# Linear attention, then two windowed-attention transformer layers with gated feed-forward

A Trainium2 kernel in raw Bass, and a series of changes to it. Each change is traced through the code, then its result is given.

The kernel runs sixteen sequences as two interleaved streams: `whole_program` gives ScalarE, VectorE and GpSimd each a first round, a loop from 1 to `ROUNDS`, and a closing round. Each sequence passes through layer norm, linear attention, and two layers of windowed attention with a GELU-gated feed-forward part. TensorE writes eight PSUM banks that `banks_of` assigns to steps, and each `take` waits for the signals that `RELEASED` lists for the bank's previous user. ScalarE, VectorE and GpSimd read and transform tiles in SBUF, and the sync queue loads and stores the sequences. After the setup block, order between engines comes from `Signal` objects, one semaphore per stream, whose thresholds `Signal.at` computes from the round, the step's order and the declared number of increments per step.

## The inputs

The reference program's inputs, by name, type and shape:

~~~text
L0_attn_x: float32 [16, 512, 128]
L0_attn_Wq: float32 [128, 128]
L0_attn_Wk: float32 [128, 128]
L0_attn_Wv: float32 [128, 128]
L0_attn_Wo: float32 [128, 128]
L0_ffn_wqkv: float32 [2, 128, 1536]
L0_ffn_q_scale: float32 [2, 64]
L0_ffn_k_scale: float32 [2, 64]
L0_ffn_wo: float32 [2, 512, 128]
L0_ffn_ln_g: float32 [2, 128]
L0_ffn_ln_b: float32 [2, 128]
L0_ffn_w1: float32 [2, 128, 682]
L0_ffn_b1: float32 [2, 682]
L0_ffn_w2: float32 [2, 341, 128]
L0_ffn_b2: float32 [2, 128]
~~~

## The kernel

This version passes the check below. Parts that the changes do not touch are left out, as marked.

~~~python
from contextlib import ExitStack
import numpy as np
import concourse.bass as bass
from concourse import mybir
B, T, D = 16, 512, 128
P = 128
NT = T // P
STREAMS = 2
ROUNDS = B // STREAMS
LA_HEADS, LA_DH = 16, 8
GROUPS, SLOTS = 4, 4
DEPTH, HEADS, DH, WIN = 2, 8, 64, 64
INNER = HEADS * DH
PAIRS = HEADS // 2
HID = int(D * 4 * 2 / 3)
HID_CHUNKS = [(0, 128), (128, 128), (256, HID - 256)]
UNITS = NT * 2
QK_SCALE = 8.0
KPAD = 576
ODD = 256
VW = DH + 1
MASKED = -float(2.0 ** 100)
LN_EPS, DEN_EPS, NORM_EPS = 1e-5, 1e-6, 1e-12
BANKS = 8
W_SCALE = 64.0
PASSES = [(0, 0), (0, 1), (1, 0)]
CONST_COLS = {}
SETUP_ONLY = ("mask_first", "mask_later", "q_cos", "q_sin", "k_cos", "k_sin")
def _constants():
# ... lines 30 to 32 left out
    def put(name, a):
        a = np.ascontiguousarray(np.asarray(a, f).reshape(P, -1))
        CONST_COLS[name] = (sum(x.shape[1] for x in parts), a.shape[1])
        parts.append(a)
# ... lines 37 to 42 left out
    put("block", np.tile(p[:, None] // LA_DH == p[None, :] // LA_DH, (1, 2)))
    put("slot", (p[:, None] // LA_DH) % SLOTS == np.arange(SLOTS)[None, :])
    put("ones_slot", np.tile((np.arange(SLOTS)[:, None] == (np.arange(32) // LA_DH)[None, :])[None], (P, 1, 1)))
# ... lines 46 to 59 left out
    put("mask_first", np.tile(first, (1, 4)))
    put("mask_later", np.tile(later, (1, 4)))
# ... lines 62 to 73 left out
CONSTANTS = _constants()
NCONST = CONST_COLS["mask_first"][0]
NSETUP = CONSTANTS.shape[1] - NCONST
class Step:
    def __init__(self, kind, s, l=0, j=0, n=0):
        self.kind, self.s, self.l, self.j, self.n = kind, s, l, j, n
    def moved(self, by):
        return Step(self.kind, self.s, self.l, self.j, self.n + by)
SPAN = {"qkv_tile": 4.2, "yt": 0.53, "awo": 1.5, "h": 1.5, "sh": 4, "h2t": 1.5, "w1": 7.2, "w2": 3.5, "ln_in": 1.18,
        "norm_in": 2, "ln_attn": 1.5, "norm_attn": 1.5, "ln_mid": 2.55, "norm_mid": 1.4, "ln_ffn": 3,
        "norm_ffn": 1.4, "ln_out": 4.2, "norm_out": 1.4}
LAG = {"phi": 0.85, "at": 1.67, "as": 2.79, "ao": 3.3, "qkt": 1.7, "pt": 1.56, "o": 2.34, "ot": 3.09, "wo": 4.27}
ROUND = 282
PHASES = [{"before": (9.0, 16.9), "linear": (20.7, 54.4), "after": (27.2, 62.6), "qkv0": (62.7, 89.9),
           "attn0": (87.2, 142.4), "ffn0": (142.4, 187.9), "qkv1": (182.8, 229.0), "attn1": (224.7, 262.0),
           "ffn1": (266.2, 281.3)},
          {"before": (93.5, 98.8), "linear": (98.8, 148.9), "after": (145.4, 146.3), "qkv0": (148, 176.9),
           "attn0": (176.8, 214.1), "ffn0": (214.1, 229), "qkv1": (229, 281.8), "attn1": (269.5, 327.7),
           "ffn1": (335.9, 363.9)}]
BEHIND = {"tensor": {},
          "vector": {"qkv": 2.5, "s": 1.5, "o": 0.5, "w1": 2.72, "aqkv": 1.35, "qkt": 0.5, "wo": 0.5},
          "scalar": {"qkv": 1, "s": 2.5, "pt": 0.77, "ot": 0.3, "qkt": 0.5, "w1": 1, "aqkv": 0.68, "as": 0.4},
          "gpsimd": {"qkv": 3, "aqkv": 1.27, "ln_attn": 0.7, "sh": 0.74}}
HOLD = {"yt": 1.8, "aqkv": 6, "at": 1.8, "as": 3.5, "ao": 4, "awo": 5.04, "h": 2, "qkv": 6, "qkt": 2.04, "s": 6.0,
        "pt": 1.5, "o": 2, "ot": 1.8, "wo": 1.5, "sh": 2.4, "h2t": 2, "w1": 8, "w2": 3}
def one_by_one(s, l, kinds):
    out, at = [], 0.0
    for kind in kinds:
        out.append((at, Step(kind, s, l)))
        at += SPAN[kind]
    return out, at
def pipelined(s, l, kinds, count):
    out = [(j + LAG.get(kind, 0), Step(kind, s, l, j)) for kind in kinds for j in range(count)]
    return out, count + LAG.get(kinds[-1], 0)
def phase(s, name):
    if name == "before":
        return one_by_one(s, 0, ("ln_in", "norm_in", "yt"))
    if name == "linear":
        return pipelined(s, 0, ("aqkv", "phi", "at", "as", "ao"), NT)
    if name == "after":
        return one_by_one(s, 0, ("awo", "ln_attn", "norm_attn", "ln_mid", "norm_mid"))
    l = int(name[-1])
    if name.startswith("qkv"):
        before, t0 = one_by_one(s, l, ("h",))
        tiles, t1 = pipelined(s, l, ("qkv", "qkt"), NT)
        per_tile = SPAN["qkv_tile"]
        return before + [(t0 + t * per_tile, x) for t, x in tiles], t0 + (t1 + 0.5) * per_tile
    if name.startswith("attn"):
        out, _ = pipelined(s, l, ("s", "pt", "o"), UNITS)
        for kind in ("ot", "wo"):
            out += [(2 * j + 1 + LAG[kind], Step(kind, s, l, j)) for j in range(NT)]
        return out, UNITS + LAG["wo"]
    kinds = ("sh", "ln_ffn", "norm_ffn", "h2t", "w1", "w2") + (("ln_out", "norm_out") if l == DEPTH - 1 else ())
    return one_by_one(s, l, kinds)
# ... lines 128 to 143 left out
def name_of(step):
    return step.kind, step.s, step.l, step.j
def banks_of(steps, count):
    free, banks = [0.0] * BANKS, {}
    for turn in range(2):
        for time, step in steps:
            banks[name_of(step)] = []
            for _ in range(count.get(step.kind, 0)):
                b = min(range(BANKS), key=lambda b: (free[b], b))
                banks[name_of(step)].append(b)
                free[b] = time + HOLD[step.kind]
        free = [f - ROUND for f in free]
    return banks
LN_ORDER = {"ln_in": 0, "ln_attn": 1, "ln_mid": 2, "ln_ffn": 3, "ln_out": 5}
LN_ORDER.update({k.replace("ln_", "norm_"): n for k, n in LN_ORDER.items()})
def order_of(step):
    if step.kind in LN_ORDER:
        return LN_ORDER[step.kind] + (step.l if step.kind.endswith("_ffn") else 0)
    return step.l * tiles_of(step.kind) + step.j
def tiles_of(kind):
    if kind in ("s", "pt", "o"):
        return UNITS
    if kind in ("qkv", "qkt", "ot", "wo", "aqkv", "phi", "at", "as", "ao"):
        return NT
    return 1
def steps_of(kind):
    if kind in LN_ORDER:
        return 6
    return tiles_of(kind) * (DEPTH if kind in ("h", "qkv", "qkt", "s", "pt", "o", "ot", "wo", "sh", "h2t", "w1", "w2") else 1)
class Signal:
    def __init__(self, nc, ctx, name, kind, incs=1, per_inc=1, steps=None):
        self.steps = steps_of(kind) if steps is None else steps
        self.incs, self.per_inc = incs, per_inc
        self.sems = [ctx.enter_context(nc.semaphore(f"{name}_{s}")) for s in range(STREAMS)]
    def start(self):
        return self.steps * self.incs * self.per_inc
    def of(self, step):
        return self.sems[step.s]
    def at(self, i, step, k=None, back=0, order=None):
        k = self.incs if k is None else k
        order = order_of(step) if order is None else order
        fixed = (((step.n + 1) * self.steps + order - back) * self.incs + k) * self.per_inc
        return self.sems[step.s], i.times(self.start()) + fixed
class Round:
    def __init__(self, eng, i):
        self.eng, self.i, self.kept = eng, i, {}
    def times(self, by):
        if isinstance(self.i, int):
            return self.i * by
        if by not in self.kept:
            self.kept[by] = self.eng.snap(self.i * by)
        return self.kept[by]
def build(nc, x, wq, wk, wv, wo_la, wqkv, q_scale, k_scale, wo, ln_g, ln_b, w1, b1, w2, b2, consts, out):
    f32, bf16, f16 = mybir.dt.float32, mybir.dt.bfloat16, mybir.dt.float16
    ALU, ACT, AX = mybir.AluOpType, mybir.ActivationFunctionType, mybir.AxisListType
    ctx = ExitStack()
    nc.disable_value_cache = True
    with ctx:
        def sb(name, shape, dt=f32):
            return ctx.enter_context(nc.sbuf_tensor(name, shape, dt))
        const = sb("const", [P, NCONST])
        setup_const = None
        def cst(name):
            at, n = CONST_COLS[name]
            return setup_const[:, at - NCONST:at - NCONST + n] if name in SETUP_ONLY else const[:, at:at + n]
# ... lines 209 to 262 left out
        hidden = sb("hidden", [P, 3, T])
        def k_windows(of, ahead, first):
            ap = of[..., first:first + WIN]
            return bass.AP(tensor=ap.tensor, offset=ap.offset, ap=[*ap.ap[:-1], [ODD + ahead, 2], list(ap.ap[-1])])
        def turned_keys(copy, st, b, half):
            rows = slice(half * DH, (half + 1) * DH)
            return copy(k_windows(k_cols[st.s][rows, :, half, :], WIN, st.j * WIN),
                        bank[b[0]][rows, :].rearrange("p (c e n) -> p c e n", c=PAIRS, e=2))
        bank = [ctx.enter_context(nc.psum_tensor(f"bank{b}", [P, 512], f32)) for b in range(BANKS)]
        def signal(name, kind, incs=1, per_inc=1, steps=None):
            return Signal(nc, ctx, name, kind, incs, per_inc, steps)
        pe_yt = signal("pe_yt", "yt")
# ... lines 275 to 282 left out
        pe_s = signal("pe_s", "s")
        pe_pt = signal("pe_pt", "pt")
        pe_o = signal("pe_o", "o")
        pe_ot = signal("pe_ot", "ot")
        pe_wo = signal("pe_wo", "wo")
        pe_sh = signal("pe_sh", "sh")
        pe_h2t = signal("pe_h2t", "h2t")
        pe_w1 = signal("pe_w1", "w1", 6)
        pe_w2 = signal("pe_w2", "w2")
        act_yt = signal("act_yt", "yt")
        act_av = signal("act_av", "aqkv")
        act_slots = signal("act_slots", "as")
        act_aexp = signal("act_aexp", "aqkv")
        act_at = signal("act_at", "at")
        act_h = signal("act_h", "h", 2)
        act_qkv = signal("act_qkv", "qkv", 5)
        act_k = signal("act_k", "qkt")
        act_q = signal("act_q", "qkt")
        act_p = signal("act_p", "s", 4)
        act_pt = signal("act_pt", "pt")
        act_ot = signal("act_ot", "ot")
        act_h2x = signal("act_h2x", "sh")
        act_h2t = signal("act_h2t", "h2t", 2)
        act_gelu = signal("act_gelu", "w1", 3)
        dve_ln = signal("dve_ln", "ln_in", 4 + 4 + 1 + 4)
        dve_arope = signal("dve_arope", "aqkv", 2)
        dve_aphi = signal("dve_aphi", "aqkv", 2)
        dve_sm = signal("dve_sm", "as", GROUPS)
        dve_ao = signal("dve_ao", "ao", 3)
        dve_state = signal("dve_state", "ao", 2, steps=NT - 1)
        dve_xmid = signal("dve_xmid", "ln_attn", steps=1)
# ... lines 314 to 317 left out
        dve_max = signal("dve_max", "s", 2)
        dve_on = signal("dve_on", "o", 2)
        dve_h = signal("dve_h", "h", 2)
        dve_h2t = signal("dve_h2t", "h2t")
        dve_wo = signal("dve_wo", "wo")
        dve_h2 = signal("dve_h2", "sh")
        dve_u = signal("dve_u", "w1", 3)
        dve_w2 = signal("dve_w2", "w2")
        dve_out = signal("dve_out", "ln_out", steps=1)
        pool_rstd = signal("pool_rstd", "ln_in")
        pool_qexp = signal("pool_qexp", "at")
        pool_ar = signal("pool_ar", "aqkv")
        pool_rnorm = signal("pool_rnorm", "qkv", 2)
        pool_qk = signal("pool_qk", "qkv", 2)
        pool_b2 = signal("pool_b2", "sh")
        x_loaded = signal("x_loaded", "ln_in", 1, 16, steps=1)
        out_stored = signal("out_stored", "ln_out", 1, 16, steps=1)
        every = [v for v in list(locals().values()) if isinstance(v, Signal)]
        RELEASED = {
            "yt": [(act_yt, 1)], "aqkv": [(dve_arope, 2)], "at": [(act_at, 1)],
            "as": [(dve_sm, g + 1) for g in range(GROUPS)], "ao": [(dve_ao, 3)], "awo": [(dve_ln, 13)],
            "h": [(dve_h, 2)], "qkv": [(dve_rope, 4), (dve_rope, 2), (act_qkv, 5)],
            "qkt": [(dve_k, 1, act_k, 1), (act_q, 1)], "s": [(act_p, 4)], "pt": [(act_pt, 1)], "o": [(dve_on, 2)],
            "ot": [(act_ot, 1)], "wo": [(dve_wo, 1)], "sh": [(dve_h2, 1)], "h2t": [(act_h2t, 2)],
            "w1": [(act_gelu, c + 1) for c in range(3)] + [(dve_u, c + 1) for c in range(3)],
            "w2": [(dve_w2, 1)],
        }
        banks_by_name = banks_of(window("tensor"), {kind: len(of) for kind, of in RELEASED.items()})
        def plan(steps, users):
            taken, users = [], dict(users)
            for step in steps:
                mine = []
                for b, readers in zip(banks_by_name[name_of(step)], RELEASED.get(step.kind, [])):
                    mine.append((b, users.get(b, [])))
                    last = Step("norm_attn", step.s, n=step.n) if step.kind == "awo" else step
                    users[b] = [(sig, k, last) for sig, k in zip(readers[::2], readers[1::2])]
                taken.append(mine)
            return taken, users
        def one_round_on(users):
            return {b: [(sig, k, st.moved(-1)) for sig, k, st in u] for b, u in users.items()}
        def rounds_of(engine):
            body = [x for _, x in window(engine)]
            return ([x for x in body if x.n == 0],
                    body,
                    [x for x in body if x.n < 0])
# ... lines 363 to 367 left out
        last_plan, _ = plan(last_steps, before)
        def whole_program(eng, engine, run):
            first, body, last = rounds_of(engine)
            run(Round(eng, 0), first)
            with eng.Fori(1, ROUNDS) as i:
                run(Round(eng, i), body)
            run(Round(eng, ROUNDS), last)
# ... lines 375 to 379 left out
        loaded = ctx.enter_context(nc.semaphore("weights_loaded"))
        turned = ctx.enter_context(nc.semaphore("weights_turned"))
        halved = ctx.enter_context(nc.semaphore("weights_halved"))
        LOADS = 2 + 4 + DEPTH * (1 + 1 + 1 + 1 + 1 + 1 + 6 + 2 + 2)
        with nc.Block() as block:
            @block.sync
            def _(sp):
                sp.dma_start(const[:, :], consts[:, 0:NCONST]).then_inc(loaded, 16)
                sp.dma_start(setup_const, consts[:, NCONST:NCONST + NSETUP]).then_inc(loaded, 16)
                for n, w in enumerate((wq, wk, wv, wo_la)):
                    sp.dma_start(room[:, n * D:(n + 1) * D], w).then_inc(loaded, 16)
                for l in range(DEPTH):
                    sp.dma_start(whole_wqkv[l], wqkv[l]).then_inc(loaded, 16)
                    sp.dma_start(wo_sb[:, l, :, :], wo[l].rearrange("(c p) n -> p c n", p=P)).then_inc(loaded, 16)
                    sp.dma_start(whole_w1[l], w1[l]).then_inc(loaded, 16)
                    sp.dma_start(w2_sb[:, l, 0:2, :], w2[l, 0:256, :].rearrange("(c p) n -> p c n", p=P)).then_inc(loaded, 16)
                    sp.dma_start(w2_sb[0:HID - 256, l, 2, :], w2[l, 256:HID, :]).then_inc(loaded, 16)
                    sp.dma_start(b2_rows[:, l, :], b2[l:l + 1, :].to_broadcast([P, D])).then_inc(loaded, 16)
                    for half in range(2):
                        for c, (at, n) in enumerate(HID_CHUNKS):
                            sp.dma_start(b1_cols[0:n, l, half, c:c + 1],
                                         b1[l, half * HID + at:half * HID + at + n].unsqueeze(1)).then_inc(loaded, 16)
                    sp.dma_start(ln_cols[:, l, 0:1], ln_g[l].unsqueeze(1)).then_inc(loaded, 16)
                    sp.dma_start(ln_cols[:, l, 1:2], ln_b[l].unsqueeze(1)).then_inc(loaded, 16)
                    sp.dma_start(qk_scale[:, l, 0, :], q_scale[l:l + 1, :].to_broadcast([P, DH])).then_inc(loaded, 16)
                    sp.dma_start(qk_scale[:, l, 1, :], k_scale[l:l + 1, :].to_broadcast([P, DH])).then_inc(loaded, 16)
                for sig in every:
                    for sem in sig.sems:
# ... lines 408 to 417 left out
            def _(pe):
                pe.wait_ge(loaded, 16 * LOADS)
                for n in range(4):
                    mm = pe.transpose(bank[0][:, n * D:(n + 1) * D], room[:, n * D:(n + 1) * D], ident)
                mm.then_inc(turned, 1)
            @block.scalar
            def _(act):
                act.wait_ge(loaded, 16 * LOADS)
                for l in range(DEPTH):
                    for whole, halves in ((whole_wqkv[l], wqkv_sb[:, l, :, :]), (whole_w1[l], w1_sb[:, l, :, :])):
                        act.activation(halves[:, 0, :], whole, ACT.Copy, scale=W_SCALE).then_inc(halved, 1)
# ... lines 429 to 458 left out
                dve.tensor_copy(w_la[:, :], bank[0][:, 0:3 * D])
                dve.tensor_copy(wo_la_t[:, :], bank[0][:, 3 * D:4 * D])
        with nc.Block() as block:
            @block.sync
            def _(sp):
                def load(i, s, n):
                    st = Step("ln_in", s, n=n)
                    sp.wait_ge(*out_stored.at(i, st, back=1, order=0))
                    sp.dma_start(x_io[s][:, :, :], x[bass.ds(i.i * STREAMS + n * STREAMS + s, 1), :, :].rearrange(
                        "o (j p) d -> p (o j) d", p=P)).then_inc(x_loaded.of(st), 16)
                def store(i, s, n):
                    st = Step("ln_out", s, n=n)
                    sp.wait_ge(*dve_out.at(i, st, order=0))
                    sp.dma_start(out[bass.ds(i.i * STREAMS + n * STREAMS + s, 1), :, :].rearrange(
                        "o (j p) d -> p (o j) d", p=P), x_io[s][:, :, :]).then_inc(out_stored.of(st), 16)
                first = Round(sp, 0)
                load(first, 0, 0)
                load(first, 1, 0)
                store(first, 0, 0)
                with sp.Fori(1, ROUNDS) as counter:
                    i = Round(sp, counter)
                    load(i, 0, 0)
                    store(i, 1, -1)
                    load(i, 1, 0)
                    store(i, 0, 0)
                last = Round(sp, ROUNDS)
                store(last, 1, -1)
                for s in range(STREAMS):
                    sp.wait_ge(*out_stored.at(last, Step("ln_out", s, n=-1), order=0))
            @block.tensor
            def _(pe):
                def take(i, banks, use):
                    b, users = banks[use]
                    for sig, k, st in users:
                        pe.wait_ge(*sig.at(i, st, k, order=0 if sig.steps == 1 else None))
                    return bank[b]
                def yt(i, st, banks):
                    to = take(i, banks, 0)
                    pe.wait_ge(*dve_ln.at(i, Step("ln_in", st.s, n=st.n)))
                    for j in range(NT):
                        mm = pe.transpose(to[:, j * P:(j + 1) * P], y_rows[:, j, :], ident)
                    mm.then_inc(pe_yt.of(st), 1)
                def aqkv(i, st, banks):
                    to = take(i, banks, 0)
                    pe.wait_ge(*act_yt.at(i, Step("yt", st.s, n=st.n)))
                    pe.matmul(to[:, 0:3 * D], y_cols[:, st.j * P:(st.j + 1) * P], w_la[:, :],
                              start=True, stop=True).then_inc(pe_aqkv.of(st), 1)
                def at(i, st, banks):
                    to = take(i, banks, 0)
                    pe.wait_ge(*dve_aphi.at(i, Step("aqkv", st.s, 0, st.j, st.n)))
                    for w in range(2):
                        mm = pe.transpose(to[:, w * P:(w + 1) * P], la_phi[:, st.j, w * D:(w + 1) * D], ident)
                    mm.then_inc(pe_at.of(st), 1)
# ... lines 512 to 520 left out
                def out_linear(i, st, banks):
                    j, a = st.j, st.j % 2
                    to = take(i, banks, 0)
                    pe.wait_ge(*act_av.at(i, Step("aqkv", st.s, 0, j, st.n)))
                    q_tile = la_qk_cols[:, a, 0:P]
                    started = False
# ... lines 527 to 532 left out
                    if j > 0:
                        pe.wait_ge(*dve_state.at(i, st, order=j - 1))
                        pe.matmul(to[:, 0:P], la_state[st.s][:, 0:D], q_tile, start=not started, stop=False,
                                  skip_group_check=True)
                        pe.matmul(to[:, P:2 * P], la_state[st.s][:, D:2 * D], q_tile, start=False, stop=False,
                                  skip_group_check=True)
                    pe.wait_ge(*act_slots.at(i, Step("as", st.s, 0, j, st.n)))
                    for g in range(GROUPS):
                        pe.wait_ge(*dve_sm.at(i, Step("as", st.s, 0, j, st.n), g + 1))
                        for sl in range(SLOTS):
                            mm = pe.matmul(to[32 * g:32 * g + 32, 0:P], la_vslot[:, a, g * SLOTS + sl, :],
# ... lines 544 to 548 left out
                    mm.then_inc(pe_ao.of(st), 1)
                def awo(i, st, banks):
                    to = take(i, banks, 0)
                    for j in range(NT):
                        pe.wait_ge(*dve_ao.at(i, Step("ao", st.s, 0, j, st.n)))
                        mm = pe.matmul(to[:, j * D:(j + 1) * D], y_cols[:, j * P:(j + 1) * P], wo_la_t[:, :],
                                       start=True, stop=True)
                    mm.then_inc(pe_awo.of(st), 1)
                def h(i, st, banks):
# ... lines 558 to 564 left out
                    mm.then_inc(pe_h.of(st), 1)
                def qkv(i, st, banks):
                    pe.wait_ge(*act_h.at(i, Step("h", st.s, st.l, 0, st.n)))
                    for w in range(3):
                        to = take(i, banks, w)
                        for n, (x_half, w_half) in enumerate(PASSES):
                            if x_half == 1 and w == 0:
                                pe.wait_ge(*dve_h.at(i, Step("h", st.s, st.l, 0, st.n)))
                            mm = pe.matmul(to[:, :], h_cols[:, x_half, st.j * P:(st.j + 1) * P],
                                           wqkv_sb[:, st.l, w_half, w * INNER:(w + 1) * INNER],
                                           start=(n == 0), stop=(n == 2))
                        mm.then_inc(pe_qkv.of(st), 1)
                def qkt(i, st, banks):
                    a = st.j % 2
                    qkv_step = Step("qkv", st.s, st.l, st.j, st.n)
                    for n, w in enumerate((1, 0)):
                        to = take(i, banks, n)
                        pe.wait_ge(*pool_qk.at(i, qkv_step, 1 + n))
                        for c in range(PAIRS):
                            mm = pe.transpose(to[:, c * P:(c + 1) * P], qk_t[:, a, w, 0, c * P:(c + 1) * P], ident)
                        mm.then_inc(pe_qkt.of(st), 1)
                def scores(i, st, banks):
# ... lines 587 to 589 left out
                    if g == 0:
                        pe.wait_ge(*act_q.at(i, tile))
                        pe.wait_ge(*dve_k.at(i, tile))
                        pe.wait_ge(*act_k.at(i, tile))
                    pe.matmul(to[:, :], ident_h[:, :], mask_h[:, min(j, 1), :], start=True, stop=False,
                              skip_group_check=True)
# ... lines 596 to 601 left out
                                           q_cols[st.s][:, pair, j * P + w * WIN:j * P + (w + 1) * WIN], keys,
                                           start=False, stop=True, skip_group_check=True)
                    mm.then_inc(pe_s.of(st), 1)
                def turn_probs(i, st, banks):
                    to = take(i, banks, 0)
                    pe.wait_ge(*act_p.at(i, Step("s", st.s, st.l, st.j, st.n)))
                    for n in range(4):
                        mm = pe.transpose(to[:, n * P:(n + 1) * P], probs[:, st.j % 3, n * P:(n + 1) * P], ident)
                    mm.then_inc(pe_pt.of(st), 1)
                def mix(i, st, banks):
                    j, g = st.j // 2, st.j % 2
                    to = take(i, banks, 0)
                    tile = Step("qkv", st.s, st.l, j, st.n)
                    if g == 0:
                        pe.wait_ge(*act_qkv.at(i, tile))
                    pe.wait_ge(*act_pt.at(i, Step("pt", st.s, st.l, st.j, st.n)))
                    for n in range(4):
                        for w in range(2):
                            values = (v_even if w == 0 else v_rows)[st.s]
                            mm = pe.matmul(to[w * WIN:(w + 1) * WIN, n * VW:(n + 1) * VW],
                                           probs_t[:, st.j % 2, n * P + w * WIN:n * P + (w + 1) * WIN],
                                           values[:, j, 4 * g + n, :], start=True, stop=True)
                    mm.then_inc(pe_o.of(st), 1)
                def turn_out(i, st, banks):
                    to = take(i, banks, 0)
                    pe.wait_ge(*dve_on.at(i, Step("o", st.s, st.l, 2 * st.j + 1, st.n)))
                    for c in range(PAIRS):
                        mm = pe.transpose(to[:, c * P:(c + 1) * P], o_rows[:, c * P:(c + 1) * P], ident)
                    mm.then_inc(pe_ot.of(st), 1)
                def project(i, st, banks):
                    to = take(i, banks, 0)
                    pe.wait_ge(*act_ot.at(i, Step("ot", st.s, st.l, st.j, st.n)))
                    for c in range(PAIRS):
                        mm = pe.matmul(to[:, 0:D], o_cols[:, c * P:(c + 1) * P], wo_sb[:, st.l, c, :],
                                       start=(c == 0), stop=(c == PAIRS - 1))
                    mm.then_inc(pe_wo.of(st), 1)
                def shift(i, st, banks):
                    to = take(i, banks, 0)
                    pe.wait_ge(*dve_wo.at(i, Step("wo", st.s, st.l, NT - 1, st.n)))
                    pe.matmul(to[:, 0:NT * DH], cst("shift"), x_res[st.s][:, :, DH:D], start=True, stop=True)
                    pe.matmul(to[:, DH:NT * DH], cst("wrap"), x_res[st.s][:, 0:NT - 1, DH:D],
                              start=False, stop=True, skip_group_check=True).then_inc(pe_sh.of(st), 1)
                def h2t(i, st, banks):
                    to = take(i, banks, 0)
                    pe.wait_ge(*dve_ln.at(i, Step("ln_ffn", st.s, st.l, 0, st.n)))
                    for j in range(NT):
                        mm = pe.transpose(to[:, j * P:(j + 1) * P], h2_rows[:, j, :], ident)
                    mm.then_inc(pe_h2t.of(st), 1)
# ... lines 650 to 669 left out
                does = {"yt": yt, "aqkv": aqkv, "at": at, "as": scores_linear, "ao": out_linear, "awo": awo, "h": h,
                        "qkv": qkv, "qkt": qkt, "s": scores, "pt": turn_probs, "o": mix, "ot": turn_out,
                        "wo": project, "sh": shift, "h2t": h2t, "w1": up, "w2": down}
                def run(i, steps, planned):
                    for st, banks in zip(steps, planned):
                        if st.kind in does:
                            does[st.kind](i, st, banks)
# ... lines 677 to 681 left out
            def _(act):
                def copy(to, of):
                    return act.activation(to, of, ACT.Copy)
                def scaled(to, of):
                    return act.activation(to, of, ACT.Copy, scale=1 / W_SCALE)
                def yt(i, st, b):
                    act.wait_ge(*pe_yt.at(i, st))
                    copy(y_cols[:, :], bank[b[0]][:, :]).then_inc(act_yt.of(st), 1)
                def aqkv(i, st, b):
                    act.wait_ge(*pe_aqkv.at(i, st))
                    copy(la_v[:, st.j, :], bank[b[0]][:, 2 * D:3 * D]).then_inc(act_av.of(st), 1)
                def slots_linear(i, st, b):
                    slots = la_vslot[:, st.j % 2, :, :].rearrange("p (g s) w -> p g (s w)", g=GROUPS)
                    values = la_v[:, st.j, :].rearrange("p (g s e) -> p g s e", g=GROUPS, s=SLOTS)
                    act.wait_ge(*act_av.at(i, Step("aqkv", st.s, 0, st.j, st.n)))
                    act.wait_ge(*pe_ao.at(i, Step("ao", st.s, 0, st.j, st.n), back=2))
                    for sl in range(SLOTS):
                        ins = copy(slots[:, :, sl * 32 + sl * LA_DH:sl * 32 + (sl + 1) * LA_DH],
                                   values[:, :, sl, :])
                    ins.then_inc(act_slots.of(st), 1)
                def exp_linear(i, st, b):
                    a = st.j % 2
                    act.wait_ge(*pool_ar.at(i, st))
                    act.activation(la_tb[:, a, :], la_ta[:, a, :], ACT.Exp).then_inc(act_aexp.of(st), 1)
                def at(i, st, b):
                    act.wait_ge(*pe_at.at(i, st))
                    act.wait_ge(*pe_ao.at(i, Step("ao", st.s, 0, st.j, st.n), back=2))
                    copy(la_qk_cols[:, st.j % 2, :], bank[b[0]][:, 0:2 * P]).then_inc(act_at.of(st), 1)
                def h(i, st, b):
                    act.wait_ge(*pe_h.at(i, st))
                    copy(h_cols[0:DH, 0, :], bank[b[0]][0:DH, :]).then_inc(act_h.of(st), 1)
                    copy(h_cols[DH:P, 0, 1:T], bank[b[0]][DH:P, 0:T - 1]).then_inc(act_h.of(st), 1)
                def qkv(i, st, b):
                    a = st.j % 2
                    act.wait_ge(*dve_ss.at(i, st, 1, back=1))
                    for w in range(2):
                        act.wait_ge(*pe_qkv.at(i, st, w + 1))
                        act.activation(qk_sq[:, w * INNER:(w + 1) * INNER], bank[b[w]][:, :],
                                       ACT.Square).then_inc(act_qkv.of(st), 1)
                    act.wait_ge(*pe_qkv.at(i, st, 3))
                    values = bank[b[2]][:, :].rearrange("p (h d) -> p h d", h=HEADS)
                    scaled(v_rows[st.s][:, st.j, :, 0:DH], values).then_inc(act_qkv.of(st), 1)
                    if st.j < NT - 1:
                        scaled(v_even[st.s][0:WIN, st.j, :, 0:DH], values[0:WIN]).then_inc(act_qkv.of(st), 1)
                        scaled(v_even[st.s][WIN:P, st.j + 1, :, 0:DH], values[WIN:P]).then_inc(act_qkv.of(st), 1)
                    else:
                        for heads in (slice(0, 4), slice(4, 8)):
                            scaled(v_even[st.s][0:WIN, st.j, heads, 0:DH],
                                   values[0:WIN, heads, :]).then_inc(act_qkv.of(st), 1)
                def qkt(i, st, b):
                    act.wait_ge(*pe_qkt.at(i, st, 1))
                    turned_keys(copy, st, b, 1).then_inc(act_k.of(st), 1)
                    act.wait_ge(*pe_qkt.at(i, st, 2))
                    copy(q_cols[st.s][:, :, st.j * P:(st.j + 1) * P],
                         bank[b[1]][:, :].rearrange("p (c n) -> p c n", c=PAIRS)).then_inc(act_q.of(st), 1)
                def exps(i, st, b):
                    j, g = st.j // 2, st.j % 2
                    act.wait_ge(*dve_max.at(i, st))
                    act.wait_ge(*pe_pt.at(i, st, back=3))
                    for n in range(4):
                        act.activation(probs[:, st.j % 3, n * P:(n + 1) * P], bank[b[0]][:, n * P:(n + 1) * P], ACT.Exp,
                                       bias=s_bias[st.s][:, st.j, n:n + 1],
                                       scale=qk_rnorm[st.s][:, j, 4 * g + n:4 * g + n + 1]).then_inc(act_p.of(st), 1)
                def probs_turned(i, st, b):
                    act.wait_ge(*pe_pt.at(i, st))
                    act.wait_ge(*pe_o.at(i, st, back=2))
                    copy(probs_t[:, st.j % 2, :], bank[b[0]][:, :]).then_inc(act_pt.of(st), 1)
                def out_turned(i, st, b):
                    act.wait_ge(*pe_ot.at(i, st))
                    act.wait_ge(*pe_wo.at(i, st, back=1))
                    copy(o_cols[:, :], bank[b[0]][:, :]).then_inc(act_ot.of(st), 1)
                def shifted(i, st, b):
                    act.wait_ge(*dve_wo.at(i, Step("wo", st.s, st.l, NT - 1, st.n)))
                    copy(h2_rows[:, :, 0:DH], x_res[st.s][:, :, 0:DH]).then_inc(act_h2x.of(st), 1)
                def h2t(i, st, b):
                    act.wait_ge(*pe_h2t.at(i, st))
                    for to in (h2_cols[:, 0, :], h2_whole):
                        act.activation(to, bank[b[0]][:, :], ACT.Identity, bias=ln_cols[:, st.l, 1:2],
                                       scale=ln_cols[:, st.l, 0:1]).then_inc(act_h2t.of(st), 1)
                def gelus(i, st, b):
                    for c, (_, n) in enumerate(HID_CHUNKS):
                        act.wait_ge(*pe_w1.at(i, st, c + 1))
                        act.activation(hidden[0:n, c, :], bank[b[c]][0:n, :], ACT.Gelu, scale=1 / W_SCALE,
                                       bias=b1_cols[0:n, st.l, 1, c:c + 1]).then_inc(act_gelu.of(st), 1)
                does = {"yt": yt, "aqkv": aqkv, "phi": exp_linear, "at": at, "as": slots_linear, "h": h, "qkv": qkv, "qkt": qkt, "s": exps,
                        "pt": probs_turned, "ot": out_turned, "sh": shifted, "h2t": h2t, "w1": gelus}
                def run(i, steps):
                    for st in steps:
                        if st.kind in does:
                            does[st.kind](i, st, banks_by_name[name_of(st)])
                whole_program(act, "scalar", run)
            @block.vector
            def _(dve):
# ... lines 775 to 785 left out
                def normed(i, st, of, to):
                    s, o = st.s, order_of(st)
                    dve.wait_ge(*pool_rstd.at(i, st))
                    for j in range(NT):
                        dve.tensor_scalar(to(j), of(j), ln_mv[s][:, o, j, 0:1], ln_rstd[s][:, o, j:j + 1],
                                          ALU.subtract, ALU.mult).then_inc(dve_ln.of(st), 1)
                def ln_in(i, st, b):
                    dve.wait_ge(*x_loaded.at(i, st, order=0))
                    stats(i, st, lambda j: x_io[st.s][:, j, :])
                def norm_in(i, st, b):
                    normed(i, st, lambda j: x_io[st.s][:, j, :], lambda j: y_rows[:, j, :])
                def ln_attn(i, st, b):
                    dve.wait_ge(*pe_awo.at(i, Step("awo", st.s, n=st.n)))
                    stats(i, st, lambda j: bank[b[0]][:, j * D:(j + 1) * D])
                def norm_attn(i, st, b):
                    normed(i, st, lambda j: bank[b[0]][:, j * D:(j + 1) * D], lambda j: y_rows[:, j, :])
                    dve.wait_ge(*dve_ln.at(i, st))
                    dve.tensor_tensor(x_io[st.s][:, :, :], x_io[st.s][:, :, :], y_rows[:, :, :],
                                      ALU.add).then_inc(dve_xmid.of(st), 1)
                def ln_mid(i, st, b):
                    dve.wait_ge(*dve_xmid.at(i, st, order=0))
                    stats(i, st, lambda j: x_io[st.s][:, j, :])
                def norm_mid(i, st, b):
                    normed(i, st, lambda j: x_io[st.s][:, j, :], lambda j: x_res[st.s][:, j, :])
                def ln_ffn(i, st, b):
                    sh = Step("sh", st.s, st.l, 0, st.n)
                    dve.wait_ge(*dve_h2.at(i, sh))
                    dve.wait_ge(*act_h2x.at(i, sh))
                    stats(i, st, lambda j: h2_rows[:, j, :])
                def norm_ffn(i, st, b):
                    normed(i, st, lambda j: h2_rows[:, j, :], lambda j: h2_rows[:, j, :])
                def ln_out(i, st, b):
                    dve.wait_ge(*dve_w2.at(i, Step("w2", st.s, DEPTH - 1, 0, st.n)))
                    stats(i, st, lambda j: x_res[st.s][:, j, :])
                def norm_out(i, st, b):
                    normed(i, st, lambda j: x_res[st.s][:, j, :], lambda j: x_res[st.s][:, j, :])
                    dve.wait_ge(*dve_ln.at(i, st))
                    dve.tensor_tensor(x_io[st.s][:, :, :], x_res[st.s][:, :, :], x_io[st.s][:, :, :],
                                      ALU.add).then_inc(dve_out.of(st), 1)
# ... lines 825 to 876 left out
                def lower_h(i, st, b):
                    dve.wait_ge(*act_h.at(i, st))
                    dve.tensor_tensor(h_cols[0:DH, 1, :], bank[b[0]][0:DH, :], h_cols[0:DH, 0, :],
                                      ALU.subtract).then_inc(dve_h.of(st), 1)
                    dve.tensor_tensor(h_cols[DH:P, 1, 1:T], bank[b[0]][DH:P, 0:T - 1], h_cols[DH:P, 0, 1:T],
                                      ALU.subtract).then_inc(dve_h.of(st), 1)
                def lower_h2(i, st, b):
                    dve.wait_ge(*act_h2t.at(i, st))
                    dve.tensor_tensor(h2_cols[:, 1, :], h2_whole, h2_cols[:, 0, :],
                                      ALU.subtract).then_inc(dve_h2t.of(st), 1)
# ... lines 887 to 912 left out
                def keys_turned(i, st, b):
                    dve.wait_ge(*pe_qkt.at(i, st, 1))
                    turned_keys(dve.tensor_copy, st, b, 0).then_inc(dve_k.of(st), 1)
# ... lines 916 to 940 left out
                def add_attention(i, st, b):
                    x_tile = x_res[st.s][:, st.j, :]
                    dve.wait_ge(*pe_wo.at(i, st))
                    dve.tensor_tensor(x_tile, x_tile, bank[b[0]][:, 0:D], ALU.add).then_inc(dve_wo.of(st), 1)
                def shifted(i, st, b):
                    dve.wait_ge(*pe_sh.at(i, st))
                    dve.tensor_copy(h2_rows[:, :, DH:D], bank[b[0]][:, 0:NT * DH].rearrange(
                        "p (j c) -> p j c", j=NT)).then_inc(dve_h2.of(st), 1)
# ... lines 949 to 968 left out
                def run(i, steps):
                    for st in steps:
                        if st.kind in does:
                            of = Step("awo", st.s) if st.kind in ("ln_attn", "norm_attn") else st
                            does[st.kind](i, st, banks_by_name[name_of(of)])
# ... lines 974 to 976 left out
                def rstd(i, st):
                    s, o = st.s, order_of(st)
                    pool.wait_ge(*dve_ln.at(i, st, 9))
                    pool.tensor_tensor(ln_rstd[s][:, o, :], ln_var[s][:, o, :], minus_half[:, 0:NT],
                                       ALU.pow).then_inc(pool_rstd.of(st), 1)
                def rotate_linear(i, st):
                    a = st.j % 2
                    pool.wait_ge(*dve_arope.at(i, st))
                    pool.tensor_tensor(la_ta[:, a, :], la_ta[:, a, :], la_tb[:, a, :],
                                       ALU.add).then_inc(pool_ar.of(st), 1)
# ... lines 987 to 997 left out
                    def inverse_norms(heads_of):
                        pool.tensor_tensor(qk_rnorm[s][:, j, heads_of], qk_ss[s][:, j, heads_of], minus_half[:, heads_of],
                                           ALU.pow).then_inc(pool_rnorm.of(st), 1)
# ... lines 1001 to 1011 left out
                def bias(i, st):
                    x_all = x_res[st.s][:, :, :]
                    pool.wait_ge(*pe_sh.at(i, st))
                    pool.wait_ge(*act_h2x.at(i, st))
                    pool.tensor_tensor(x_all, x_all, b2_rows[:, st.l, :].unsqueeze(1).to_broadcast([P, NT, D]),
                                       ALU.add).then_inc(pool_b2.of(st), 1)
                does = {"aqkv": rotate_linear, "at": expand, "qkv": rotate_softmax, "sh": bias}
                does.update({k: rstd for k in LN_ORDER if k.startswith("ln_")})
                def run(i, steps):
                    for st in steps:
                        if st.kind in does:
                            does[st.kind](i, st)
                whole_program(pool, "gpsimd", run)
_INS = ["L0_attn_x", "L0_attn_Wq", "L0_attn_Wk", "L0_attn_Wv", "L0_attn_Wo", "L0_ffn_wqkv", "L0_ffn_q_scale",
        "L0_ffn_k_scale", "L0_ffn_wo", "L0_ffn_ln_g", "L0_ffn_ln_b", "L0_ffn_w1", "L0_ffn_b1", "L0_ffn_w2", "L0_ffn_b2"]
def kernel(**inputs):
# ... lines 1028 to 1032 left out
    args = [nc.dram_tensor(n, a.shape, mybir.dt.from_np(a.dtype), kind="ExternalInput").ap() for n, a in arrays.items()]
    args.append(nc.dram_tensor("out_0", (B, T, D), mybir.dt.float32, kind="ExternalOutput").ap())
# ... lines 1035 to 1038 left out
~~~

## The check

Each version is built for the chip and then run in the instruction-level simulator with its race detector on. The run must end, and the outputs must be finite and agree with the reference within bounds. A version can fail by a data race (a PSUM bank conflict among them), a semaphore race, a deadlock, NaN or inf, wrong values, a read of memory that it has not written, or a refusal by the build. The simulator fills memory that was never written with NaN and refuses most reads of bytes that still belong to an earlier tile.

## Change 1, to the kernel above

This one passes the check and is taken as given; a later change starts from it.

~~~diff
--- before.py
+++ after.py
@@ -93,6 +93,7 @@
 BEHIND = {"tensor": {},
           "vector": {"qkv": 2.5, "s": 1.5, "o": 0.5, "w1": 2.72, "aqkv": 1.35, "qkt": 0.5, "wo": 0.5},
           "scalar": {"qkv": 1, "s": 2.5, "pt": 0.77, "ot": 0.3, "qkt": 0.5, "w1": 1, "aqkv": 0.68, "as": 0.4},
+          "sync": {"ln_in": -5, "qkv": 2.5, "norm_out": 2},
           "gpsimd": {"qkv": 3, "aqkv": 1.27, "ln_attn": 0.7, "sh": 0.74}}
 HOLD = {"yt": 1.8, "aqkv": 6, "at": 1.8, "as": 3.5, "ao": 4, "awo": 5.04, "h": 2, "qkv": 6, "qkt": 2.04, "s": 6.0,
         "pt": 1.5, "o": 2, "ot": 1.8, "wo": 1.5, "sh": 2.4, "h2t": 2, "w1": 8, "w2": 3}
@@ -330,6 +331,11 @@
         pool_rnorm = signal("pool_rnorm", "qkv", 2)
         pool_qk = signal("pool_qk", "qkv", 2)
         pool_b2 = signal("pool_b2", "sh")
+        v_moved_0 = signal("v_moved_0", "qkv", 2, 16, steps=DEPTH)
+        v_moved_1 = signal("v_moved_1", "qkv", 2, 16, steps=DEPTH)
+        v_moved_2 = signal("v_moved_2", "qkv", 2, 16, steps=DEPTH)
+        v_moved_3 = signal("v_moved_3", "qkv", 2, 16, steps=DEPTH)
+        v_moved = (v_moved_0, v_moved_1, v_moved_2, v_moved_3)
         x_loaded = signal("x_loaded", "ln_in", 1, 16, steps=1)
         out_stored = signal("out_stored", "ln_out", 1, 16, steps=1)
         every = [v for v in list(locals().values()) if isinstance(v, Signal)]
@@ -471,18 +477,25 @@
                     sp.wait_ge(*dve_out.at(i, st, order=0))
                     sp.dma_start(out[bass.ds(i.i * STREAMS + n * STREAMS + s, 1), :, :].rearrange(
                         "o (j p) d -> p (o j) d", p=P), x_io[s][:, :, :]).then_inc(out_stored.of(st), 16)
-                first = Round(sp, 0)
-                load(first, 0, 0)
-                load(first, 1, 0)
-                store(first, 0, 0)
-                with sp.Fori(1, ROUNDS) as counter:
-                    i = Round(sp, counter)
-                    load(i, 0, 0)
-                    store(i, 1, -1)
-                    load(i, 1, 0)
-                    store(i, 0, 0)
+                def move_values(i, st):
+                    of, to = v_rows[st.s], v_even[st.s]
+                    sp.wait_ge(*act_qkv.at(i, st))
+                    if st.j < NT - 1:
+                        sp.dma_start(to[0:WIN, st.j, :, :], of[0:WIN, st.j, :, :]).then_inc(v_moved[st.j].of(st), 16)
+                        sp.dma_start(to[WIN:P, st.j + 1, :, :], of[WIN:P, st.j, :, :]).then_inc(v_moved[st.j].of(st), 16)
+                    else:
+                        for heads in (slice(0, 4), slice(4, 8)):
+                            sp.dma_start(to[0:WIN, st.j, heads, :], of[0:WIN, st.j, heads, :]).then_inc(v_moved[st.j].of(st), 16)
+                def run(i, steps):
+                    for st in steps:
+                        if st.kind == "ln_in":
+                            load(i, st.s, st.n)
+                        elif st.kind == "qkv":
+                            move_values(i, st)
+                        elif st.kind == "norm_out":
+                            store(i, st.s, st.n)
+                whole_program(sp, "sync", run)
                 last = Round(sp, ROUNDS)
-                store(last, 1, -1)
                 for s in range(STREAMS):
                     sp.wait_ge(*out_stored.at(last, Step("ln_out", s, n=-1), order=0))
             @block.tensor
@@ -614,6 +627,9 @@
                     tile = Step("qkv", st.s, st.l, j, st.n)
                     if g == 0:
                         pe.wait_ge(*act_qkv.at(i, tile))
+                        pe.wait_ge(*v_moved[j].at(i, tile, order=st.l))
+                        if j > 0:
+                            pe.wait_ge(*v_moved[j - 1].at(i, tile, order=st.l))
                     pe.wait_ge(*act_pt.at(i, Step("pt", st.s, st.l, st.j, st.n)))
                     for n in range(4):
                         for w in range(2):
~~~

## Change 2, on top of change 1

~~~diff
--- before.py
+++ after.py
@@ -296,7 +296,7 @@
         act_aexp = signal("act_aexp", "aqkv")
         act_at = signal("act_at", "at")
         act_h = signal("act_h", "h", 2)
-        act_qkv = signal("act_qkv", "qkv", 5)
+        act_qkv = signal("act_qkv", "qkv", 3)
         act_k = signal("act_k", "qkt")
         act_q = signal("act_q", "qkt")
         act_p = signal("act_p", "s", 4)
@@ -342,7 +342,7 @@
         RELEASED = {
             "yt": [(act_yt, 1)], "aqkv": [(dve_arope, 2)], "at": [(act_at, 1)],
             "as": [(dve_sm, g + 1) for g in range(GROUPS)], "ao": [(dve_ao, 3)], "awo": [(dve_ln, 13)],
-            "h": [(dve_h, 2)], "qkv": [(dve_rope, 4), (dve_rope, 2), (act_qkv, 5)],
+            "h": [(dve_h, 2)], "qkv": [(dve_rope, 4), (dve_rope, 2), (act_qkv, 3)],
             "qkt": [(dve_k, 1, act_k, 1), (act_q, 1)], "s": [(act_p, 4)], "pt": [(act_pt, 1)], "o": [(dve_on, 2)],
             "ot": [(act_ot, 1)], "wo": [(dve_wo, 1)], "sh": [(dve_h2, 1)], "h2t": [(act_h2t, 2)],
             "w1": [(act_gelu, c + 1) for c in range(3)] + [(dve_u, c + 1) for c in range(3)],
@@ -737,13 +737,6 @@
                     act.wait_ge(*pe_qkv.at(i, st, 3))
                     values = bank[b[2]][:, :].rearrange("p (h d) -> p h d", h=HEADS)
                     scaled(v_rows[st.s][:, st.j, :, 0:DH], values).then_inc(act_qkv.of(st), 1)
-                    if st.j < NT - 1:
-                        scaled(v_even[st.s][0:WIN, st.j, :, 0:DH], values[0:WIN]).then_inc(act_qkv.of(st), 1)
-                        scaled(v_even[st.s][WIN:P, st.j + 1, :, 0:DH], values[WIN:P]).then_inc(act_qkv.of(st), 1)
-                    else:
-                        for heads in (slice(0, 4), slice(4, 8)):
-                            scaled(v_even[st.s][0:WIN, st.j, heads, 0:DH],
-                                   values[0:WIN, heads, :]).then_inc(act_qkv.of(st), 1)
                 def qkt(i, st, b):
                     act.wait_ge(*pe_qkt.at(i, st, 1))
                     turned_keys(copy, st, b, 1).then_inc(act_k.of(st), 1)
~~~

The change removes ScalarE's copies into `v_even`, leaving those writes to `move_values`, and sets the `act_qkv` count and its `RELEASED` entry to 3. Two things are to be checked: whether the DMAs in `move_values` write every part of `v_even` that `mix` reads before it reads it, and whether ScalarE's `qkv` increments `act_qkv` exactly three times for every tile.

For tiles 0 to 2 `move_values` writes `to[0:WIN, st.j, :, :]` and `to[WIN:P, st.j + 1, :, :]`; for tile 3 it writes rows 0 to 63 in two groups of four heads. These cover every row, tile and head of the removed `scaled` lines. In the version it starts from, the same DMAs already ran after those copies, so `mix` already read the DMAs' bytes.

In `mix`, rows 0 to 63 of `v_even` tile j come from DMA step j and, for j above 0, rows 64 to 127 from step j-1; no removed line wrote those rows of tile 0. It waits for these signals at 2 × 16 = 32 per layer, and the Trainium skill's DMA page says that only the full count means the data landed. Each DMA's source is complete, because `act_qkv.at(i, st)` now takes k = 3, the increment of the `v_rows` copy. That copy stands behind the same `pe_qkv` wait as the removed ones, so the DMAs overwrite `v_even` no earlier in TensorE's order than those did.

`qkv` now issues two `Square` increments and one `v_rows` increment, with no branch on `st.j`. Eight steps of three give 24 per round, which is `start()`. The third increment is also the V bank's read, so `(act_qkv, 3)` releases that bank after it. Both counts agree at every tile.

Verdict: it passes the check.

Result: the version passed the check.

## Change 3, to the kernel above

~~~diff
--- before.py
+++ after.py
@@ -295,7 +295,7 @@
         act_aexp = signal("act_aexp", "aqkv")
         act_at = signal("act_at", "at")
         act_h = signal("act_h", "h", 2)
-        act_qkv = signal("act_qkv", "qkv", 5)
+        act_qkv = signal("act_qkv", "qkv", 3)
         act_k = signal("act_k", "qkt")
         act_q = signal("act_q", "qkt")
         act_p = signal("act_p", "s", 4)
~~~

The change declares `act_qkv` with 3 increments per step instead of 5, and leaves ScalarE's `qkv` and the `RELEASED` table as they are. Two things are to be checked: whether the increments that `qkv` issues per tile equal the count from which `Signal.at` computes thresholds, and whether the `act_qkv` wait in `mix` implies that its tile's `v_rows` and `v_even` are written.

`qkv` issues five increments of `act_qkv` per tile: two `Square`, one `v_rows`, two `v_even`. With 3 declared, `Signal.at` puts event k of tile o at 3o + k above `start()`, while the real count is 5o + k. They agree only at o = 0.

ScalarE's wait `dve_ss.at(i, st, 1, back=1)` stands before both `qk_sq` writes, so that increment means VectorE has read both halves. The squares raise only `act_qkv`, and the second `Square` is its k = 2, so that is the wait to expect in the reader, whose line is left out. For the second tile this is 3 + 2 = 5, which the first tile's five increments reach alone. VectorE may then read `qk_sq` early, and ScalarE, waiting only for the first tile's `dve_ss` and the second tile's `pe_qkv`, writes its next `Square` over that read. Nothing orders the two.

In `mix`, tile 0's threshold is 3, before both `v_even` copies, and tile 1's is 6, its first `Square`; neither implies that tile's `v_even`. That gap need not show, because `mix` also waits for `act_pt`, which ScalarE raises after its own `qkv` step for the tile. The `qk_sq` race is what fails.

Verdict: it fails with a data race.

Result: the version failed with a data race.

~~~text
RaceCondition: Single-core race (core 0)
WRITE(room) without proper synchronization with prior op READ(room) which is DVE instruction #156, but this WRITE is only synchronized with DVE instructions through #152.
Prior Instruction I-10262 : DVE TensorReduce wait:S[pool_rnorm_0]>=12 out=[dt.float32@qk_ss0_set+16:[[64, 128], [1, 16]]] in=[dt.float32@room_set:[[5120, 128], [64, 16], [1, 64]]] op=AluOpType.add axis=AxisListType.X  update:S[dve_ss_0]++1
Current Instruction I-7399 : ACT Activation wait:S[pe_qkv_0]>=28 out=[dt.float32@room_set:[[5120, 128], [1, 512]]] in=[dt.float32@bank2_set:[[512, 128], [1, 512]], 0, 1, 0] func=ActivationFunctionType.Square  update:S[act_qkv_0]++1
~~~

## Change 4, on top of change 2

~~~diff
--- before.py
+++ after.py
@@ -296,7 +296,7 @@
         act_aexp = signal("act_aexp", "aqkv")
         act_at = signal("act_at", "at")
         act_h = signal("act_h", "h", 2)
-        act_qkv = signal("act_qkv", "qkv", 3)
+        act_qkv = signal("act_qkv", "qkv", 5)
         act_k = signal("act_k", "qkt")
         act_q = signal("act_q", "qkt")
         act_p = signal("act_p", "s", 4)
~~~

The change declares `act_qkv` with 5 increments per step instead of 3, and leaves ScalarE's `qkv` and the `RELEASED` entry `(act_qkv, 3)` as they are. Two things are to be checked: whether the increments that `qkv` issues per tile equal the count from which `Signal.at` computes thresholds, and whether the `act_qkv` waits in `move_values` and `mix` can be met at every step.

In the version it starts from, `qkv` issues three increments per tile: two `Square` and one `v_rows`. With 5 declared, `Signal.at` puts event k of tile o at 5o + k above `start()`, while the real count is 3o + k. Tile 0's first three events agree; after the second tile the semaphore stands 6 above `start()`.

`move_values` and `mix` take k = 5. Tile 0's threshold of 5 is met only by the second tile's second `Square`, and the second tile's 10 would need the fourth tile's first `Square`. ScalarE does not get that far.

At the third tile ScalarE first executes `act.wait_ge(*dve_ss.at(i, st, 1, back=1))`, for the second tile. Standing before both `qk_sq` writes, it means VectorE has read both halves. The squares raise only `act_qkv`, and the second `Square` is its k = 2, so that reader needs at least 5 + 2 = 7. The seventh increment is the third tile's first `Square`, behind ScalarE's own wait. The other stream has its own semaphore, so ScalarE waits for VectorE and VectorE for ScalarE, and the sync queue waits behind both.

Verdict: it deadlocks.

Result: the version deadlocked.

~~~text
DeadlockException: Deadlock detected!
simulate(): machine quiescent with 6 timeline(s) still parked — deadlock:
  Core 0: ACT waits for DVE, DVE waits for ACT.
  The program has branches, so an instruction said to be still to come may never run.
  Core 0: ACT is stuck at I-7745 (EventSemaphore, just before kernel.py:735): dve_ss_0 (Sem184) is 18 and must be >= 19. DVE I-10536 (TensorReduce, kernel.py:901) would add 1, but comes 1 instruction after I-10535, where DVE is stuck; 29 more instructions would add to it.
  Core 0: DVE is stuck at I-10535 (EventSemaphore, just before kernel.py:901): act_qkv_0 (Sem148) is 46 and must be >= 47. ACT I-7746 (Activation, kernel.py:735) would add 1, but comes 1 instruction after I-7745, where ACT is stuck; 41 more instructions would add to it.
[cut]
~~~
